# A change to a kernel

A Trainium2 kernel in Tile for eight cores. Each change is traced through the code before it is run; then its result is given, and at the end why.

## The inputs

From the reference program:

~~~python
kernel_name = 'mk_seq_postln_d1_jaxref_r8_ab09dc'
~~~

The reference program's inputs, by name, type and shape, before any split over the cores:

~~~text
L0_attn_hidden_states: bfloat16 [16, 512, 128]
L0_attn_Wq: bfloat16 [128, 128]
L0_attn_Wk: bfloat16 [128, 128]
L0_attn_Wv: bfloat16 [128, 128]
L0_attn_Wb: bfloat16 [128, 16]
L0_attn_Wo: bfloat16 [128, 128]
L0_attn_ln1: bfloat16 [128]
L0_attn_ln2: bfloat16 [128]
L0_attn_Wg: bfloat16 [128, 512]
L0_attn_Wu: bfloat16 [128, 512]
L0_attn_Wd: bfloat16 [512, 128]
L0_ffn_weight_fp8: bfloat16 [128, 128]
L0_ffn_bias: bfloat16 [128]
L0_ffn_input_scale: bfloat16 [1]
L0_ffn_weight_scale: bfloat16 [1]
~~~

## The kernel

This version passes the check below.

~~~python
import ml_dtypes
import numpy as np
from concourse import mybir
import concourse.bass as bass
OP = mybir.AluOpType
AF = mybir.ActivationFunctionType
AX = mybir.AxisListType
PE, ACT, DVE, POOL = (getattr(mybir.EngineType, n) for n in ("PE", "Activation", "DVE", "Pool"))
BF = mybir.dt.bfloat16
FH = mybir.dt.float16
F32 = mybir.dt.float32
I32 = mybir.dt.int32
NB = 2
T = 16
C = 64
CB_ = 32
POFF = [sum((15 - r) * C for r in range(s)) for s in range(16)]
QOFF = [sum(2 * (16 - 2 * r) * C for r in range(s)) for s in range(9)]
PN = 120 * C
QN = 144 * C
def input_shard_spec():
    return {"L0_attn_hidden_states": (("core_a", "core_b", "hbm"), None, None)}
def _consts():
    p = np.arange(128)
    eye = np.eye(128, dtype=np.float32)
    blk = (p[:, None] // 8 == p[None, :] // 8).astype(np.float32)
    i4 = (p[:, None] % 32 == np.arange(32)[None, :]).astype(np.float32)
    sm = ((p[:, None] // 8) % 4 == np.arange(32)[None, :] // 8).astype(np.float32)
    pm = (p[:, None] // 32 == np.arange(128)[None, :] // 32).astype(np.float32)
    cm = (p[:, None] % 8 == np.arange(8)[None, :]).astype(np.float32)
    ck = np.repeat(cm, 128, axis=1)
    qm = (p[:, None] // 32 == np.arange(4)[None, :]).astype(np.float32)
    first = np.concatenate([eye, blk, i4, sm, pm, -eye], 1)
    return first.astype(ml_dtypes.bfloat16), ck.astype(ml_dtypes.bfloat16), np.concatenate([cm, qm], 1)
def kernel(tc, ins, outs):
    nc = tc.nc
    ve, sc, pe, gp, sy = nc.vector, nc.scalar, nc.tensor, nc.gpsimd, nc.sync
    i = {k.replace("L0_", ""): v for k, v in ins.items()}
    cmat, cmask, cvec = _consts()
    cmat_d, cmask_d, cvec_d = (nc.inline_tensor(a, name=n) for a, n in ((cmat, "cmat"), (cmask, "cmask"), (cvec, "cvec")))
    with tc.sbuf_pool(name="sb", bufs=1) as sb, tc.sbuf_pool(name="wk", bufs=2) as wk, \
            tc.psum_pool(name="mm", bufs=4) as pmm, tc.psum_pool(name="big", bufs=1) as pbig:
        def tl(name, shape, dt=FH, tag=None):
            return sb.tile(shape, dt, name=name, tag=tag or name)
        def mm(dt=F32):
            return pmm.tile([128, 512], dt, name="mm", tag="mm")
        def bank(k, shape):
            return pbig.tile(shape, F32, name="big", tag=f"big{k}")
        x = tl("x", [128, 2, NB, 2, 128], BF)
        xv = i["attn_hidden_states"].rearrange("b (h p j) d -> b p h (j d)", h=2, j=2)
        xo = lambda b: x[:, :, b].rearrange("p h j d -> p h (j d)")
        sy.dma_start(out=xo(0), in_=xv[0])
        sc.dma_start(out=xo(1), in_=xv[1])
        CB = tl("CB", [128, cmat.shape[1]], BF)
        gp.dma_start(out=CB[:], in_=cmat_d[:, :])
        def load(name, shape, src, eng, dt=BF):
            t = tl(name, shape, dt)
            eng.dma_start(out=t[:], in_=src)
            return t
        wk_ = load("wk_", [128, 128], i["attn_Wk"][:, :], sy)
        ln1 = load("ln1", [128, 1], i["attn_ln1"][:].unsqueeze(1), gp)
        wq = load("wq", [128, 128], i["attn_Wq"][:, :], sy)
        wb = load("wb", [128, 16], i["attn_Wb"][:, :], gp)
        wv = load("wv", [128, 128], i["attn_Wv"][:, :], sy)
        CV = load("CV", [128, 12], cvec_d[:, :], sy, F32)
        CK = load("CK", [128, 1024], cmask_d[:, :], sy)
        ln2 = load("ln2", [128, 1], i["attn_ln2"][:].unsqueeze(1), sy)
        wo = load("wo", [128, 128], i["attn_Wo"][:, :], sy)
        wg = load("wg", [128, 512], i["attn_Wg"][:, :], sy)
        wu = load("wu", [128, 512], i["attn_Wu"][:, :], sy)
        wd = load("wd", [128, 4, 128], i["attn_Wd"].rearrange("(j p) d -> p j d", p=128), sy)
        w8 = load("w8", [128, 128], i["ffn_weight_fp8"][:, :], sy)
        bias = load("bias", [128, 128], i["ffn_bias"][:].unsqueeze(0).to_broadcast([128, 128]), sy)
        isc = load("isc", [128, 1], i["ffn_input_scale"][:].unsqueeze(0).to_broadcast([128, 1]), sy)
        wsc = load("wsc", [128, 1], i["ffn_weight_scale"][:].unsqueeze(0).to_broadcast([128, 1]), sy)
        def const(name, v, n=1):
            t = tl(name, [128, n], F32)
            ve.memset(t[:], v)
            return t
        eps6, half, warm = const("eps6", 1e-6), const("half", -0.5, 4), const("warm", 0.0)
        sc.activation(warm[:], eps6[:], AF.Sqrt)
        hot = tl("hot", [128, 512], BF)
        ve.memset(hot[:], 0.0)
        spin = mm()
        for _ in range(10):
            pe.matmul(spin[:], lhsT=hot[:, :128], rhs=hot[:], start=True, stop=True)
        l1f, l2f, isf, iinv, osc = (tl(n, [128, 1], F32) for n in ("l1f", "l2f", "isf", "iinv", "osc"))
        CH = tl("CH", [128, 576])
        ve.tensor_copy(CH[:], CB[:])
        CKH = tl("CKH", [128, 8, 128])
        idh, oneh, i4h, smh = CH[:, 0:128], CH[:, 128:256], CH[:, 256:288], CH[:, 288:320]
        padm, nidh = CH[:, 320:448].rearrange("p (g k) -> p g k", g=4), CH[:, 448:576]
        idb, oneb = CB[:, 0:128], CB[:, 128:256]
        ve.tensor_copy(l1f[:], ln1[:])
        wbx = tl("wbx", [128, 16, 8], BF)
        w8T = tl("w8T", [128, 128], BF)
        def late_params():
            gp.tensor_copy(CKH[:].rearrange("p c d -> p (c d)"), CK[:])
            ve.tensor_copy(l2f[:], ln2[:])
            ve.tensor_copy(isf[:], isc[:])
            ve.reciprocal(iinv[:], isf[:])
            ve.tensor_tensor(osc[:], isf[:], wsc[:], OP.mult)
            pw = mm(BF)
            pe.transpose(pw[:, 0:128], w8[:], idb)
            sc.copy(w8T[:], pw[:, 0:128])
        def rsqrt(out, v, eps, scale, n, name):
            u = tl(name, [128, n], F32)
            ve.tensor_scalar(u[:], v, scale, eps, OP.mult, OP.add)
            gp.tensor_tensor(out, u[:], half[:, :n], OP.pow)
        fl = lambda a: a.rearrange("p t c -> p (t c)")
        part = lambda a, b: a.rearrange("p t (h b c) -> p b t h c", h=2, b=NB)[:, b]
        own = lambda a: a.rearrange("p (t h c) -> p t h c", t=T, h=2)
        X, K = tl("X", [128, T, 3, C]), tl("K", [128, T, C])
        vs, nb_ = tl("vs", [128, T, C], tag="s0"), tl("nb", [128, T, C], tag="s1")
        nk, r2k, rq = tl("nk", [128, T, C], tag="s2"), tl("r2k", [128, T, C], F32, tag="s3"), tl("rq", [128, T, C])
        V, c_ = tl("V", [128, T, C], tag="s4"), tl("c", [128, T, C], F32)
        PK, GK = tl("PK", [128, PN], tag="PK"), tl("GK", [128, PN], tag="GK")
        PQ, GQ = tl("PQ", [128, QN], tag="PQ"), tl("GQ", [128, QN])
        for k in range(8):
            o = QOFF[k] + (16 - 2 * k) * C
            gp.memset(PQ[:, o:o + C], 0.0)
        ss, r1 = tl("ss", [128, 4, NB], F32), tl("r1", [128, 4, NB], F32)
        last = {}
        def squares(b):
            for j in range(4):
                xj = x[:, j // 2, b, j % 2, :]
                sqx = wk.tile([128, 128], BF, name="sqx")
                sc.activation(sqx[:], xj, AF.Square, accum_out=ss[:, j, b:b + 1])
            sc.activation(r1[:, :, b], ss[:, :, b], AF.Sqrt, bias=eps6[:], scale=1.0 / 128)
            ve.reciprocal(r1[:, :, b], r1[:, :, b])
        def front(b):
            xh = tl(f"xh{b}", [128, 4, 128])
            pt = mm(FH)
            xt = tl(f"xt{b}", [128, T, CB_])
            for h in range(2):
                for j in (2 * h, 2 * h + 1):
                    ve.tensor_scalar(xh[:, j, :], x[:, h, b, j % 2, :], r1[:, j, b:b + 1], None, OP.mult)
                    pe.transpose(pt[:, 128 * j:128 * j + 128], xh[:, j, :], idh)
                ve.tensor_scalar(xt[:, :, 16 * h:16 * h + 16].rearrange("p (q j) c -> p j c q", j=2),
                                 pt[:, 256 * h:256 * h + 256].rearrange("p (j c q) -> p j c q", j=2, q=8),
                                 l1f[:], None, OP.mult)
            yield
            def proj(w, o, f, sc_=1.0):
                p = mm()
                pe.matmul(p[:], lhsT=w, rhs=fl(xt[:]), start=True, stop=True)
                sc.activation(o, own(p[:]), f, scale=sc_)
            def norm(s_):
                sq = wk.tile([128, 512], BF, name="sq", tag="sq")
                ve.tensor_tensor(own(sq[:]), s_, s_, OP.mult)
                p = mm()
                pe.matmul(p[:], lhsT=oneb, rhs=sq[:], start=True, stop=True)
                rt = wk.tile([128, 512], F32, name="rt", tag=f"rt{b}")
                sc.activation(rt[:], p[:], AF.Ln, bias=eps6[:])
                return rt
            proj(wk_[:], part(K[:], b), AF.Silu)
            yield
            proj(wq[:], part(X[:, :, 2, :], b), AF.Silu)
            yield
            proj(wv[:], part(vs[:], b), AF.Silu)
            yield
            th = tl(f"th{b}", [128, 512])
            proj(wbx[:].rearrange("p h d -> p (h d)"), own(th[:]), AF.Tanh, 0.5)
            last[b] = ve.tensor_scalar(part(nb_[:], b), own(th[:]), -0.5, -0.5, OP.mult, OP.add)
            yield
            rtk = norm(part(K[:], b))
            yield
            rtq = norm(part(X[:, :, 2, :], b))
            yield
            sc.activation(part(r2k[:], b), own(rtk[:]), AF.Exp, scale=-1.0)
            yield
            sc.activation(part(nk[:], b), own(rtk[:]), AF.Exp, scale=0.5)
            yield
            sc.activation(part(rq[:], b), own(rtq[:]), AF.Exp, scale=-0.5)
            yield
        def pk_row(r, eng):
            m = 15 - r
            eng.tensor_tensor(PK[:, POFF[r]:POFF[r] + m * C].rearrange("p (t c) -> p t c", c=C), K[:, r + 1:, :],
                              K[:, r, :].unsqueeze(1).to_broadcast([128, m, C]), OP.mult)
        def gram(P, G, k):
            p = mm()
            pe.matmul(p[:], lhsT=oneh, rhs=P[:, k:k + 512], start=True, stop=True)
            sc.copy(G[:, k:k + 512], p[:])
        def pq_row(r):
            m = T - r
            o = QOFF[r // 2] + (r % 2) * (m + 2) * C
            gp.tensor_tensor(PQ[:, o:o + m * C].rearrange("p (t c) -> p t c", c=C), X[:, r:, 2, :],
                             K[:, r, :].unsqueeze(1).to_broadcast([128, m, C]), OP.mult)
        def by_tokens(o, src, j0, n):
            kj = wk.tile([128, 4, T, 8], FH, name="kj")
            ve.tensor_copy(kj[:, :n], src[:, :, 8 * j0:8 * (j0 + n)].rearrange("p t (j c) -> p j t c", c=8))
            pt = mm(FH)
            for j in range(n):
                pe.transpose(pt[:, 128 * j:128 * j + 128], kj[:, j].rearrange("p t c -> p (t c)"), idh)
            sc.copy(o[:, j0:j0 + n].rearrange("p j d -> p (j d)"), pt[:, :128 * n])
        kt, km = tl("kt", [128, 8, 128]), tl("km", [128, 8, 8, 128])
        def mask_k(c, h):
            ve.tensor_scalar(km[:, 4 * h:4 * h + 4, c, :], kt[:, 4 * h:4 * h + 4], CV[:, c:c + 1], None, OP.mult)
        def init():
            for k in range(2):
                ts = slice(8 * k, 8 * k + 8)
                a = bank(k, [128, 8, 2, C])
                acc.append(a)
                ve.tensor_tensor(V[:, ts], vs[:, ts], nk[:, ts], OP.mult)
                for q in range(2):
                    t4 = slice(8 * k + 4 * q, 8 * k + 4 * q + 4)
                    pe.matmul(a[:, 4 * q:4 * q + 4, 0, :], lhsT=nidh, rhs=V[:, t4], start=True, stop=True)
                    pe.matmul(a[:, 4 * q:4 * q + 4, 1, :], lhsT=idh, rhs=K[:, t4], start=False, stop=True, skip_group_check=True)
                ve.tensor_tensor(c_[:, ts], nb_[:, ts], r2k[:, ts], OP.mult)
        acc = []
        fill = [(c, h) for h in range(2) for c in range(8)]
        def solve():
            gk, gq = 2 * 512, 0
            for r in range(T):
                n = 15 - r
                ve.tensor_tensor(X[:, r, 0:2, :], acc[r // 8][:, r % 8],
                                 c_[:, r, :].unsqueeze(1).to_broadcast([128, 2, C]), OP.mult)
                if r == T - 1:
                    break
                g = GK[:, POFF[r]:POFF[r] + n * C].rearrange("p (t c) -> p t c", c=C)
                tm = tl(f"tm{r}_", [128, n, 2, C], tag=f"tm{r % 2}_")
                def prod(lo, hi):
                    ve.tensor_tensor(tm[:, lo:hi], g[:, lo:hi].unsqueeze(2).to_broadcast([128, hi - lo, 2, C]),
                                     X[:, r, 0:2, :].unsqueeze(1).to_broadcast([128, hi - lo, 2, C]), OP.mult)
                def add(t0, t1):
                    pe.matmul(acc[t0 // 8][:, t0 % 8:t0 % 8 + t1 - t0], lhsT=idh, rhs=tm[:, t0 - r - 1:t1 - r - 1],
                              start=False, stop=True, skip_group_check=True)
                prod(0, 1)
                add(r + 1, r + 2)
                if n > 1:
                    prod(1, n)
                    cuts = sorted({r + 2, 4, 8, 12, 16} & set(range(r + 2, 17)))
                    for t0, t1 in zip(cuts[:-1], cuts[1:]):
                        add(t0, t1)
                while gk < PN and gk < POFF[min(r + 3, 15)]:
                    gram(PK, GK, gk)
                    gk += 512
                if r >= 4:
                    for _ in range(2):
                        if gq < QN:
                            gram(PQ, GQ, gq)
                            gq += 512
                for _ in range(0 if r < 2 else 1 if r < 6 else 2):
                    if fill:
                        mask_k(*fill.pop(0))
        wt, ut, um = tl("wt", [128, 8, 128]), tl("ut", [128, 8, 128]), tl("um", [128, 8, 8, 128])
        S4 = tl("S4", [128, C, 32])
        ap, sf = tl("ap", [128, C, 4, 32], tag="PK"), tl("sf", [128, C, 4, 32], tag="GK")
        sp = []
        def mask_u(j, eng):
            eng.tensor_tensor(um[:, j], ut[:, j, :].unsqueeze(1).to_broadcast([128, 8, 128]), CKH[:], OP.mult)
        def block(j, split=False):
            p = mm()
            for g in range(4):
                o, gs = p[32 * g:32 * g + 32, :256], slice(32 * g, 32 * g + 32)
                pe.matmul(o, lhsT=wt[:, j, gs], rhs=km[:, j, :, gs], start=True, stop=True,
                          tile_position=(0, 32 * g), skip_group_check=True)
                pe.matmul(o, lhsT=CH[:, gs], rhs=i4h.unsqueeze(1).to_broadcast([128, 8, 32]), start=False, stop=True,
                          tile_position=(0, 32 * g), skip_group_check=True)
            for g in range(4):
                gs = slice(32 * g, 32 * g + 32)
                pe.matmul(sp[j // 4][gs, 8 * (j % 4):8 * (j % 4) + 8, :], lhsT=kt[:, j, gs], rhs=um[:, j, :, gs],
                          start=(j % 2 == 0), stop=True, tile_position=(0, 32 * g), skip_group_check=True)
            for g in range(4):
                o, i_ = ap[:, 8 * j:8 * j + 8, g, :], p[:, :256].rearrange("p (c k) -> p c k", k=32)
                if split and g > 1:
                    ve.tensor_scalar(o, i_, CV[:, 8 + g:9 + g], None, OP.mult)
                else:
                    sc.activation(o, i_, AF.Copy, scale=CV[:, 8 + g:9 + g])
        at = lambda b, c: 32 * (c // 16) + 16 * b + c % 16
        def pad(b, c, eng):
            k = at(b, c)
            eng.tensor_tensor(sf[:, k:k + 4], S4[:, k:k + 4, :].unsqueeze(2).to_broadcast([128, 4, 4, 32]),
                              padm.unsqueeze(1).to_broadcast([128, 4, 4, 32]), OP.mult)
        def chain(b):
            for c in range(CB_ - 1):
                k, k1 = at(b, c), at(b, c + 1)
                with tc.high_priority():
                    if c:
                        pe.matmul(sp[c // 16][:, k % 32, :], lhsT=ap[:, k].rearrange("p g k -> p (g k)"), rhs=S4[:, k, :],
                                  start=False, stop=True, skip_group_check=True)
                    ve.tensor_tensor(S4[:, k1, :], sp[c // 16][:, k % 32, :], smh, OP.mult)
                if c % 4 == 3:
                    pad(b, c - 3, ve)
                yield
        ov = outs[0].rearrange("(r b) (h p j) d -> h b p r (j d)", b=NB, h=2, j=2)
        def tail(hh):
            cs = slice(32 * hh, 32 * hh + 32)
            if hh:
                for b in range(NB):
                    pad(b, 28, ve)
            ou = bank(hh, [128, NB, 2, T, 16])
            for b in range(NB):
                k = 32 * hh + 16 * b
                pe.matmul(ou[:, b, 0], lhsT=idh, rhs=X[:, :, 0, k:k + 16], start=True, stop=True)
            for c in range(16):
                for b in range(NB):
                    k = 32 * hh + 16 * b + c
                    pe.matmul(ou[:, b, :, :, c].rearrange("p k t -> p t k"), lhsT=sf[:, k].rearrange("p g k -> p (g k)"),
                              rhs=X[:, :, 1:3, k], start=False, stop=True, skip_group_check=True)
                if c % 4 == 3:
                    yield
            U = wk.tile([128, T, 32], FH, name="U")
            sc.copy(U[:].rearrange("p t (b c) -> p b t c", b=NB), ou[:, :, 0])
            yield
            for k in range(8):
                m = T - 2 * k
                pr = wk.tile([128, 2, m, 32], FH, name="pr")
                g = GQ[:, QOFF[k]:QOFF[k + 1]].rearrange("p (e t c) -> p e t c", e=2, c=C)
                ve.tensor_tensor(pr[:], g[:, :, :, cs], U[:, 2 * k:2 * k + 2, :].unsqueeze(2).to_broadcast([128, 2, m, 32]), OP.mult)
                for b in range(NB):
                    for e in range(2):
                        pe.matmul(ou[:, b, 1, 2 * k + e:], lhsT=idh, rhs=pr[:, e, e:, 16 * b:16 * b + 16],
                                  start=False, stop=True, skip_group_check=True)
                if k % 2:
                    yield
            oT = tl("oT", [128, NB, 2, 16, 8])
            for b in range(NB):
                tj = lambda a: a.rearrange("p (q j) c -> p j c q", j=2)
                ve.tensor_tensor(oT[:, b], tj(ou[:, b, 1]), tj(rq[:, :, 32 * hh + 16 * b:32 * hh + 16 * b + 16]), OP.mult)
            yield
            xs = x[:, hh].rearrange("p b j d -> p (b j) d")
            v4 = lambda a: a.rearrange("p (j d) -> p j d", j=4)
            f4 = lambda a: a.rearrange("p j d -> p (j d)")
            ph = mm()
            for j in range(4):
                pe.matmul(ph[:, 128 * j:128 * j + 128], lhsT=oT[:, j // 2, j % 2].rearrange("p c q -> p (c q)"),
                          rhs=wo[:], start=(j == 0), stop=True, skip_group_check=True)
            h = tl("h", [128, 4, 128], F32, "s0")
            ve.tensor_tensor(h[:], v4(ph[:]), xs, OP.add)
            ss, r2 = tl(f"ssh{hh}", [128, 4], F32), tl(f"r2{hh}", [128, 4], F32)
            for j in range(4):
                sqx = wk.tile([128, 128], BF, name="sqx")
                sc.activation(sqx[:], h[:, j, :], AF.Square, accum_out=ss[:, j:j + 1])
            yield
            rsqrt(r2[:], ss[:], 1e-6, 1.0 / 128, 4, f"r2u{hh}")
            hx = tl("hx", [128, 4, 128], F32, "s2")
            gp.tensor_tensor(hx[:], h[:], xs, OP.add)
            yield
            y = tl("y", [128, 4, 128])
            pt = mm(FH)
            for j in range(4):
                sc.activation(y[:, j, :], h[:, j, :], AF.Copy, scale=r2[:, j:j + 1])
                pe.transpose(pt[:, 128 * j:128 * j + 128], y[:, j, :], idh)
            yT = tl("yT", [128, 512])
            sc.activation(yT[:], pt[:], AF.Copy, scale=l2f[:])
            yield
            a = tl("a", [128, 4, 512], BF, "s3")
            for f in range(4):
                pg, pu = mm(), mm()
                pe.matmul(pg[:], lhsT=wg[:, 128 * f:128 * f + 128], rhs=yT[:], start=True, stop=True)
                pe.matmul(pu[:], lhsT=wu[:, 128 * f:128 * f + 128], rhs=yT[:], start=True, stop=True)
                sg = wk.tile([128, 512], F32, name="sg")
                sc.activation(sg[:], pg[:], AF.Silu)
                ve.tensor_tensor(a[:, f, :], pu[:], sg[:], OP.mult)
                yield
            pd = mm()
            for j in range(4):
                for f in range(4):
                    pe.matmul(pd[:, 128 * j:128 * j + 128], lhsT=a[:, f, 128 * j:128 * j + 128], rhs=wd[:, f, :],
                              start=(j == 0 and f == 0), stop=True, skip_group_check=True)
            z = tl("z", [128, 4, 128], F32, "s4")
            ve.tensor_tensor(z[:], v4(pd[:]), hx[:], OP.add)
            yield
            def moments(z, name, inv=None):
                st, mv, rs, nm = (tl(f"{name}{q}{hh}", [128, 4] + n, F32) for q, n in (("st", [6]), ("mv", [2]), ("rs", []), ("nm", [])))
                for j in range(4):
                    ve.bn_stats(st[:, j, :], z[:, j, :])
                for j in range(4):
                    ve.bn_aggr(mv[:, j, :], st[:, j, :])
                rsqrt(rs[:], mv[:, :, 1], 1e-5, 1.0, 4, f"{name}u{hh}")
                if inv is not None:
                    ve.tensor_scalar(rs[:], rs[:], inv, None, OP.mult)
                ve.scalar_tensor_tensor(nm[:], mv[:, :, 0], -1.0, rs[:], OP.mult, OP.mult)
                return rs, nm
            rs, nm = moments(z, "l1", iinv[:])
            yield
            x1 = tl("x1", [128, 4, 128], F32, "s1")
            for j in range(4):
                sc.activation(x1[:, j, :], z[:, j, :], AF.Identity, scale=rs[:, j:j + 1], bias=nm[:, j:j + 1])
            xc, ex, xq = tl("xc", [128, 512], F32), tl("ex", [128, 512], F32), tl("xq", [128, 512])
            ve.tensor_scalar(xc[:], f4(x1[:]), 448.0, -448.0, OP.min, OP.max)
            ve.tensor_scalar(ex[:].bitcast(I32), xc[:].bitcast(I32), 0x7F800000, None, OP.bitwise_and)
            ve.tensor_scalar(ex[:], ex[:], 2.0 ** -6, 1.5 * 2.0 ** 20, OP.max, OP.mult)
            ve.tensor_tensor(xc[:], xc[:], ex[:], OP.add)
            ve.tensor_tensor(xq[:], xc[:], ex[:], OP.subtract)
            xb1 = tl("xb1", [128, 4, 128], F32)
            gp.tensor_scalar(xb1[:], x1[:], isf[:], 0.0, OP.mult, OP.add)
            gp.tensor_tensor(xb1[:], xb1[:], bias[:].unsqueeze(1).to_broadcast([128, 4, 128]), OP.add)
            yield
            pt = mm(FH)
            for j in range(4):
                pe.transpose(pt[:, 128 * j:128 * j + 128], xq[:, 128 * j:128 * j + 128], idh)
            xqT = tl("xqT", [128, 512])
            sc.copy(xqT[:], pt[:])
            po = mm()
            for j in range(4):
                pe.matmul(po[:, 128 * j:128 * j + 128], lhsT=xqT[:, 128 * j:128 * j + 128], rhs=w8T[:],
                          start=(j == 0), stop=True, skip_group_check=True)
            z2 = tl("z2", [128, 4, 128], F32)
            ve.scalar_tensor_tensor(z2[:], v4(po[:]), osc[:], xb1[:], OP.mult, OP.add)
            yield
            rs, nm = moments(z2, "l2")
            yield
            mine = tl(f"mine{hh}", [128, 512], BF)
            for j in range(4):
                sc.activation(mine[:, 128 * j:128 * j + 128], z2[:, j, :], AF.Identity, scale=rs[:, j:j + 1], bias=nm[:, j:j + 1])
            yield
            ev = tl(f"ev{hh}", [128, 8, 512], BF, tag=("PQ", "km")[hh])
            with tc.collective(replica_groups=[list(range(8))], shared_outs=[ev[:]], sems=1) as cc:
                (recv,) = cc.sems
                cc.remote_dma_broadcast_einops(ev[:], mine[:], remote_sem=recv, repeat="R p f -> S p R f")
                cc.wait_inc(recv, 16, acquire=[ev[:]])
            for b in range(NB):
                (sy if b else sc).dma_start(out=ov[hh, b], in_=ev[:, :, 256 * b:256 * b + 256])
        def run(gens):
            gens = list(gens)
            while gens:
                for g in list(gens):
                    if next(g, gens) is gens:
                        gens.remove(g)
        for b in range(NB):
            squares(b)
        gp.tensor_copy(wbx[:], wb[:].unsqueeze(2).to_broadcast([128, 16, 8]))
        run(front(b) for b in range(NB))
        for r in range(10, 15):
            pk_row(r, gp)
        for r in range(T):
            pq_row(r)
        for r in (0, 1):
            pk_row(r, ve)
        for k in range(2):
            gram(PK, GK, 512 * k)
        by_tokens(kt, K, 0, 4)
        by_tokens(kt, K, 4, 4)
        for r in range(2, 10):
            pk_row(r, ve)
        init()
        for _ in range(4):
            mask_k(*fill.pop(0))
        with tc.issue_after(last[1].ins):
            late_params()
        solve()
        chains = [chain(b) for b in range(NB)]
        with tc.manual_schedule(engines={PE}):
            ve.memset(S4[:, 0, :], 0.0)
            ve.memset(S4[:, 16, :], 0.0)
            by_tokens(ut, X[:, :, 0, :], 0, 4)
            by_tokens(wt, X[:, :, 1, :], 0, 4)
            mask_u(0, ve)
            mask_u(2, ve)
            by_tokens(ut, X[:, :, 0, :], 4, 4)
            by_tokens(wt, X[:, :, 1, :], 4, 4)
            for j in range(4, 8):
                mask_u(j, gp)
            sp += [bank(k, [128, 32, 32]) for k in range(2)]
            block(0, True)
            block(2, True)
            mask_u(1, ve)
            mask_u(3, ve)
            for c in range(17):
                for g in chains:
                    next(g)
                if c in (1, 3, 7, 9, 13, 14):
                    block({1: 1, 3: 3, 7: 4, 9: 6, 13: 5, 14: 7}[c])
        back = [tail(0)]
        for c in range(17, CB_ - 1):
            for g in chains:
                next(g)
            for g in list(back):
                if next(g, back) is back:
                    back.remove(g)
        run(back + [tail(1)])
~~~

## The check

Each version is built for the chip and then run in the instruction-level simulator with its race detector on. The run must end, and the outputs must be finite and agree with the reference within bounds. A version can fail by a data race, a semaphore race, a deadlock, NaN or inf, wrong values, a read of memory that it has not written, or a refusal by the build. The simulator fills memory that was never written with NaN and refuses most reads of bytes that still belong to an earlier tile. Tile gives a tile its slot at its first write; tiles of one tag take their slots in the order in which the code first writes them, while other ready work may be reordered; a deadlock over slots is found when the kernel is built.

## Change 1, to the kernel above

~~~diff
--- before.py
+++ after.py
@@ -193,27 +193,33 @@
                 pe.transpose(pt[:, 128 * j:128 * j + 128], kj[:, j].rearrange("p t c -> p (t c)"), idh)
             sc.copy(o[:, j0:j0 + n].rearrange("p j d -> p (j d)"), pt[:, :128 * n])
         kt, km = tl("kt", [128, 8, 128]), tl("km", [128, 8, 8, 128])
+        fill = [(c, 0) for c in range(8)]
+        def mask_kp(j):
+            gp.tensor_tensor(km[:, j], kt[:, j, :].unsqueeze(1).to_broadcast([128, 8, 128]), CKH[:], OP.mult)
         def mask_k(c, h):
             ve.tensor_scalar(km[:, 4 * h:4 * h + 4, c, :], kt[:, 4 * h:4 * h + 4], CV[:, c:c + 1], None, OP.mult)
+        acc = []
         def init():
             for k in range(2):
                 ts = slice(8 * k, 8 * k + 8)
-                a = bank(k, [128, 8, 2, C])
+                ve.tensor_tensor(V[:, ts], vs[:, ts], nk[:, ts], OP.mult)
+                ve.tensor_tensor(c_[:, ts], nb_[:, ts], r2k[:, ts], OP.mult)
+            for q in range(4):
+                a = bank(q, [128, 4, 2, C])
                 acc.append(a)
-                ve.tensor_tensor(V[:, ts], vs[:, ts], nk[:, ts], OP.mult)
-                for q in range(2):
-                    t4 = slice(8 * k + 4 * q, 8 * k + 4 * q + 4)
-                    pe.matmul(a[:, 4 * q:4 * q + 4, 0, :], lhsT=nidh, rhs=V[:, t4], start=True, stop=True)
-                    pe.matmul(a[:, 4 * q:4 * q + 4, 1, :], lhsT=idh, rhs=K[:, t4], start=False, stop=True, skip_group_check=True)
-                ve.tensor_tensor(c_[:, ts], nb_[:, ts], r2k[:, ts], OP.mult)
-        acc = []
-        fill = [(c, h) for h in range(2) for c in range(8)]
+                tq = lambda t: t.rearrange("p (i q) c -> p q i c", q=4)[:, q]
+                pe.matmul(a[:, :, 0, :], lhsT=nidh, rhs=tq(V[:]), start=True, stop=True)
+                pe.matmul(a[:, :, 1, :], lhsT=idh, rhs=tq(K[:]), start=False, stop=True, skip_group_check=True)
         def solve():
             gk, gq = 2 * 512, 0
+            later = []
             for r in range(T):
                 n = 15 - r
-                ve.tensor_tensor(X[:, r, 0:2, :], acc[r // 8][:, r % 8],
+                ve.tensor_tensor(X[:, r, 0:2, :], acc[r % 4][:, r // 4],
                                  c_[:, r, :].unsqueeze(1).to_broadcast([128, 2, C]), OP.mult)
+                for f in later:
+                    f()
+                later = []
                 if r == T - 1:
                     break
                 g = GK[:, POFF[r]:POFF[r] + n * C].rearrange("p (t c) -> p t c", c=C)
@@ -221,27 +227,31 @@
                 def prod(lo, hi):
                     ve.tensor_tensor(tm[:, lo:hi], g[:, lo:hi].unsqueeze(2).to_broadcast([128, hi - lo, 2, C]),
                                      X[:, r, 0:2, :].unsqueeze(1).to_broadcast([128, hi - lo, 2, C]), OP.mult)
-                def add(t0, t1):
-                    pe.matmul(acc[t0 // 8][:, t0 % 8:t0 % 8 + t1 - t0], lhsT=idh, rhs=tm[:, t0 - r - 1:t1 - r - 1],
+                def add(t0, k, tm=tm, r=r):
+                    pe.matmul(acc[t0 % 4][:, t0 // 4:t0 // 4 + k], lhsT=idh,
+                              rhs=tm[:, t0 - r - 1:t0 - r + 4 * (k - 1)] if k == 1 else tm[:, bass.DynSlice(t0 - r - 1, k, step=4)],
                               start=False, stop=True, skip_group_check=True)
                 prod(0, 1)
-                add(r + 1, r + 2)
+                add(r + 1, 1)
                 if n > 1:
                     prod(1, n)
-                    cuts = sorted({r + 2, 4, 8, 12, 16} & set(range(r + 2, 17)))
-                    for t0, t1 in zip(cuts[:-1], cuts[1:]):
-                        add(t0, t1)
-                while gk < PN and gk < POFF[min(r + 3, 15)]:
-                    gram(PK, GK, gk)
-                    gk += 512
-                if r >= 4:
-                    for _ in range(2):
-                        if gq < QN:
-                            gram(PQ, GQ, gq)
-                            gq += 512
-                for _ in range(0 if r < 2 else 1 if r < 6 else 2):
-                    if fill:
-                        mask_k(*fill.pop(0))
+                    for t0 in (r + 2, r + 3, r + 4):
+                        if t0 < T:
+                            add(t0, (T - 1 - t0) // 4 + 1)
+                    if r + 5 < T:
+                        later.append(lambda t0=r + 5, add=add: add(t0, (T - 1 - t0) // 4 + 1))
+                for _ in range(2):
+                    if gk < PN:
+                        gram(PK, GK, gk)
+                        gk += 512
+                    elif gq < QN:
+                        gram(PQ, GQ, gq)
+                        gq += 512
+                if r >= 3 and fill:
+                    mask_k(*fill.pop(0))
+            while gq < QN:
+                gram(PQ, GQ, gq)
+                gq += 512
         wt, ut, um = tl("wt", [128, 8, 128]), tl("ut", [128, 8, 128]), tl("um", [128, 8, 8, 128])
         S4 = tl("S4", [128, C, 32])
         ap, sf = tl("ap", [128, C, 4, 32], tag="PK"), tl("sf", [128, C, 4, 32], tag="GK")
@@ -258,7 +268,7 @@
                           tile_position=(0, 32 * g), skip_group_check=True)
             for g in range(4):
                 gs = slice(32 * g, 32 * g + 32)
-                pe.matmul(sp[j // 4][gs, 8 * (j % 4):8 * (j % 4) + 8, :], lhsT=kt[:, j, gs], rhs=um[:, j, :, gs],
+                pe.matmul(sp[j // 2][gs, 8 * (j % 2):8 * (j % 2) + 8, :], lhsT=kt[:, j, gs], rhs=um[:, j, :, gs],
                           start=(j % 2 == 0), stop=True, tile_position=(0, 32 * g), skip_group_check=True)
             for g in range(4):
                 o, i_ = ap[:, 8 * j:8 * j + 8, g, :], p[:, :256].rearrange("p (c k) -> p c k", k=32)
@@ -273,142 +283,148 @@
                               padm.unsqueeze(1).to_broadcast([128, 4, 4, 32]), OP.mult)
         def chain(b):
             for c in range(CB_ - 1):
-                k, k1 = at(b, c), at(b, c + 1)
+                k, k1, q = at(b, c), at(b, c + 1), sp[2 * (c // 16) + b]
                 with tc.high_priority():
                     if c:
-                        pe.matmul(sp[c // 16][:, k % 32, :], lhsT=ap[:, k].rearrange("p g k -> p (g k)"), rhs=S4[:, k, :],
+                        pe.matmul(q[:, c % 16, :], lhsT=ap[:, k].rearrange("p g k -> p (g k)"), rhs=S4[:, k, :],
                                   start=False, stop=True, skip_group_check=True)
-                    ve.tensor_tensor(S4[:, k1, :], sp[c // 16][:, k % 32, :], smh, OP.mult)
+                    ve.tensor_tensor(S4[:, k1, :], q[:, c % 16, :], smh, OP.mult)
                 if c % 4 == 3:
                     pad(b, c - 3, ve)
                 yield
         ov = outs[0].rearrange("(r b) (h p j) d -> h b p r (j d)", b=NB, h=2, j=2)
-        def tail(hh):
-            cs = slice(32 * hh, 32 * hh + 32)
+        mine = [tl(f"mine{hh}", [128, NB, 256], BF) for hh in range(2)]
+        F32S = ("h", "hx", "z", "x1", "xc", "ex", "xb1", "z2")
+        FHS = ("oT", "y", "yT", "xq", "xqT", "a")
+        OLD = dict(h="s0", hx="s2", z="s4", x1="s1", a="s3")
+        bufs = {}
+        def tail_bufs(hh):
             if hh:
-                for b in range(NB):
-                    pad(b, 28, ve)
-            ou = bank(hh, [128, NB, 2, T, 16])
-            for b in range(NB):
-                k = 32 * hh + 16 * b
-                pe.matmul(ou[:, b, 0], lhsT=idh, rhs=X[:, :, 0, k:k + 16], start=True, stop=True)
+                w, v = tl("w32", [128, 4096], F32, "um"), tl("w16", [128, 8192], FH, "km")
+            for n, k in enumerate(F32S):
+                bufs[k, hh] = w[:, 512 * n:512 * n + 512] if hh else tl(k, [128, 512], F32, OLD.get(k))[:]
+            for n, k in enumerate(FHS):
+                m = 2048 if k == "a" else 512
+                bufs[k, hh] = v[:, 512 * n:512 * n + m] if hh else tl(k, [128, m], FH, OLD.get(k))[:]
+        def tail(b, hh):
+            k0 = 32 * hh + 16 * b
+            cs = slice(k0, k0 + 16)
+            buf = lambda k: bufs[k, hh].rearrange("p (b f) -> p b f", b=NB)[:, b]
+            j2 = lambda a: a.rearrange("p (j d) -> p j d", j=2)
+            if hh:
+                pad(b, 28, ve)
+            ou = bank(2 * hh + b, [128, 2, T, 16])
+            pe.matmul(ou[:, 0], lhsT=idh, rhs=X[:, :, 0, cs], start=True, stop=True)
             for c in range(16):
-                for b in range(NB):
-                    k = 32 * hh + 16 * b + c
-                    pe.matmul(ou[:, b, :, :, c].rearrange("p k t -> p t k"), lhsT=sf[:, k].rearrange("p g k -> p (g k)"),
-                              rhs=X[:, :, 1:3, k], start=False, stop=True, skip_group_check=True)
-                if c % 4 == 3:
+                k = k0 + c
+                pe.matmul(ou[:, :, :, c].rearrange("p k t -> p t k"), lhsT=sf[:, k].rearrange("p g k -> p (g k)"),
+                          rhs=X[:, :, 1:3, k], start=False, stop=True, skip_group_check=True)
+                if c % 8 == 7:
                     yield
-            U = wk.tile([128, T, 32], FH, name="U")
-            sc.copy(U[:].rearrange("p t (b c) -> p b t c", b=NB), ou[:, :, 0])
+            U = wk.tile([128, T, 16], FH, name="U", tag=f"U{b}")
+            sc.copy(U[:], ou[:, 0])
             yield
             for k in range(8):
                 m = T - 2 * k
-                pr = wk.tile([128, 2, m, 32], FH, name="pr")
+                pr = wk.tile([128, 2, m, 16], FH, name="pr", tag=f"pr{b}")
                 g = GQ[:, QOFF[k]:QOFF[k + 1]].rearrange("p (e t c) -> p e t c", e=2, c=C)
-                ve.tensor_tensor(pr[:], g[:, :, :, cs], U[:, 2 * k:2 * k + 2, :].unsqueeze(2).to_broadcast([128, 2, m, 32]), OP.mult)
-                for b in range(NB):
-                    for e in range(2):
-                        pe.matmul(ou[:, b, 1, 2 * k + e:], lhsT=idh, rhs=pr[:, e, e:, 16 * b:16 * b + 16],
-                                  start=False, stop=True, skip_group_check=True)
+                ve.tensor_tensor(pr[:], g[:, :, :, cs], U[:, 2 * k:2 * k + 2, :].unsqueeze(2).to_broadcast([128, 2, m, 16]), OP.mult)
+                for e in range(2):
+                    pe.matmul(ou[:, 1, 2 * k + e:], lhsT=idh, rhs=pr[:, e, e:], start=False, stop=True, skip_group_check=True)
                 if k % 2:
                     yield
-            oT = tl("oT", [128, NB, 2, 16, 8])
-            for b in range(NB):
-                tj = lambda a: a.rearrange("p (q j) c -> p j c q", j=2)
-                ve.tensor_tensor(oT[:, b], tj(ou[:, b, 1]), tj(rq[:, :, 32 * hh + 16 * b:32 * hh + 16 * b + 16]), OP.mult)
-            yield
-            xs = x[:, hh].rearrange("p b j d -> p (b j) d")
-            v4 = lambda a: a.rearrange("p (j d) -> p j d", j=4)
-            f4 = lambda a: a.rearrange("p j d -> p (j d)")
+            oT = j2(buf("oT"))
+            tj = lambda a: a.rearrange("p (q j) c -> p j c q", j=2)
+            ve.tensor_tensor(oT.rearrange("p j (c q) -> p j c q", q=8), tj(ou[:, 1]), tj(rq[:, :, cs]), OP.mult)
+            yield
+            xs = x[:, hh, b]
             ph = mm()
-            for j in range(4):
-                pe.matmul(ph[:, 128 * j:128 * j + 128], lhsT=oT[:, j // 2, j % 2].rearrange("p c q -> p (c q)"),
-                          rhs=wo[:], start=(j == 0), stop=True, skip_group_check=True)
-            h = tl("h", [128, 4, 128], F32, "s0")
-            ve.tensor_tensor(h[:], v4(ph[:]), xs, OP.add)
-            ss, r2 = tl(f"ssh{hh}", [128, 4], F32), tl(f"r2{hh}", [128, 4], F32)
-            for j in range(4):
+            for j in range(2):
+                pe.matmul(ph[:, 128 * j:128 * j + 128], lhsT=oT[:, j], rhs=wo[:], start=(j == 0), stop=True, skip_group_check=True)
+            h = j2(buf("h"))
+            ve.tensor_tensor(h, j2(ph[:, :256]), xs, OP.add)
+            ss, r2 = tl(f"ssh{b}{hh}", [128, 2], F32), tl(f"r2{b}{hh}", [128, 2], F32)
+            for j in range(2):
                 sqx = wk.tile([128, 128], BF, name="sqx")
                 sc.activation(sqx[:], h[:, j, :], AF.Square, accum_out=ss[:, j:j + 1])
             yield
-            rsqrt(r2[:], ss[:], 1e-6, 1.0 / 128, 4, f"r2u{hh}")
-            hx = tl("hx", [128, 4, 128], F32, "s2")
-            gp.tensor_tensor(hx[:], h[:], xs, OP.add)
-            yield
-            y = tl("y", [128, 4, 128])
+            rsqrt(r2[:], ss[:], 1e-6, 1.0 / 128, 2, f"r2u{b}{hh}")
+            hx = j2(buf("hx"))
+            gp.tensor_tensor(hx, h, xs, OP.add)
+            yield
+            y = j2(buf("y"))
             pt = mm(FH)
-            for j in range(4):
+            for j in range(2):
                 sc.activation(y[:, j, :], h[:, j, :], AF.Copy, scale=r2[:, j:j + 1])
                 pe.transpose(pt[:, 128 * j:128 * j + 128], y[:, j, :], idh)
-            yT = tl("yT", [128, 512])
-            sc.activation(yT[:], pt[:], AF.Copy, scale=l2f[:])
-            yield
-            a = tl("a", [128, 4, 512], BF, "s3")
+            yT = buf("yT")
+            sc.activation(yT, pt[:, :256], AF.Copy, scale=l2f[:])
+            yield
+            a = buf("a").rearrange("p (f t) -> p f t", f=4)
             for f in range(4):
-                pg, pu = mm(), mm()
-                pe.matmul(pg[:], lhsT=wg[:, 128 * f:128 * f + 128], rhs=yT[:], start=True, stop=True)
-                pe.matmul(pu[:], lhsT=wu[:, 128 * f:128 * f + 128], rhs=yT[:], start=True, stop=True)
-                sg = wk.tile([128, 512], F32, name="sg")
-                sc.activation(sg[:], pg[:], AF.Silu)
-                ve.tensor_tensor(a[:, f, :], pu[:], sg[:], OP.mult)
+                pg = mm()
+                pe.matmul(pg[:, :256], lhsT=wg[:, 128 * f:128 * f + 128], rhs=yT, start=True, stop=True)
+                pe.matmul(pg[:, 256:], lhsT=wu[:, 128 * f:128 * f + 128], rhs=yT, start=False, stop=True, skip_group_check=True)
+                sg = wk.tile([128, 256], F32, name="sg", tag=f"sg{b}")
+                sc.activation(sg[:], pg[:, :256], AF.Silu)
+                ve.tensor_tensor(a[:, f, :], pg[:, 256:], sg[:], OP.mult)
                 yield
             pd = mm()
-            for j in range(4):
+            for j in range(2):
                 for f in range(4):
                     pe.matmul(pd[:, 128 * j:128 * j + 128], lhsT=a[:, f, 128 * j:128 * j + 128], rhs=wd[:, f, :],
                               start=(j == 0 and f == 0), stop=True, skip_group_check=True)
-            z = tl("z", [128, 4, 128], F32, "s4")
-            ve.tensor_tensor(z[:], v4(pd[:]), hx[:], OP.add)
+            z = j2(buf("z"))
+            ve.tensor_tensor(z, j2(pd[:, :256]), hx, OP.add)
             yield
             def moments(z, name, inv=None):
-                st, mv, rs, nm = (tl(f"{name}{q}{hh}", [128, 4] + n, F32) for q, n in (("st", [6]), ("mv", [2]), ("rs", []), ("nm", [])))
-                for j in range(4):
+                st, mv, rs, nm = (tl(f"{name}{q}{b}{hh}", [128, 2] + n, F32) for q, n in (("st", [6]), ("mv", [2]), ("rs", []), ("nm", [])))
+                for j in range(2):
                     ve.bn_stats(st[:, j, :], z[:, j, :])
-                for j in range(4):
+                for j in range(2):
                     ve.bn_aggr(mv[:, j, :], st[:, j, :])
-                rsqrt(rs[:], mv[:, :, 1], 1e-5, 1.0, 4, f"{name}u{hh}")
+                rsqrt(rs[:], mv[:, :, 1], 1e-5, 1.0, 2, f"{name}u{b}{hh}")
                 if inv is not None:
                     ve.tensor_scalar(rs[:], rs[:], inv, None, OP.mult)
                 ve.scalar_tensor_tensor(nm[:], mv[:, :, 0], -1.0, rs[:], OP.mult, OP.mult)
                 return rs, nm
             rs, nm = moments(z, "l1", iinv[:])
             yield
-            x1 = tl("x1", [128, 4, 128], F32, "s1")
-            for j in range(4):
+            x1 = j2(buf("x1"))
+            for j in range(2):
                 sc.activation(x1[:, j, :], z[:, j, :], AF.Identity, scale=rs[:, j:j + 1], bias=nm[:, j:j + 1])
-            xc, ex, xq = tl("xc", [128, 512], F32), tl("ex", [128, 512], F32), tl("xq", [128, 512])
-            ve.tensor_scalar(xc[:], f4(x1[:]), 448.0, -448.0, OP.min, OP.max)
-            ve.tensor_scalar(ex[:].bitcast(I32), xc[:].bitcast(I32), 0x7F800000, None, OP.bitwise_and)
-            ve.tensor_scalar(ex[:], ex[:], 2.0 ** -6, 1.5 * 2.0 ** 20, OP.max, OP.mult)
-            ve.tensor_tensor(xc[:], xc[:], ex[:], OP.add)
-            ve.tensor_tensor(xq[:], xc[:], ex[:], OP.subtract)
-            xb1 = tl("xb1", [128, 4, 128], F32)
-            gp.tensor_scalar(xb1[:], x1[:], isf[:], 0.0, OP.mult, OP.add)
-            gp.tensor_tensor(xb1[:], xb1[:], bias[:].unsqueeze(1).to_broadcast([128, 4, 128]), OP.add)
+            xc, ex, xq = buf("xc"), buf("ex"), buf("xq")
+            ve.tensor_scalar(xc, buf("x1"), 448.0, -448.0, OP.min, OP.max)
+            ve.tensor_scalar(ex.bitcast(I32), xc.bitcast(I32), 0x7F800000, None, OP.bitwise_and)
+            ve.tensor_scalar(ex, ex, 2.0 ** -6, 1.5 * 2.0 ** 20, OP.max, OP.mult)
+            ve.tensor_tensor(xc, xc, ex, OP.add)
+            ve.tensor_tensor(xq, xc, ex, OP.subtract)
+            xb1 = j2(buf("xb1"))
+            gp.tensor_scalar(xb1, x1, isf[:], 0.0, OP.mult, OP.add)
+            gp.tensor_tensor(xb1, xb1, bias[:].unsqueeze(1).to_broadcast([128, 2, 128]), OP.add)
             yield
             pt = mm(FH)
-            for j in range(4):
+            for j in range(2):
                 pe.transpose(pt[:, 128 * j:128 * j + 128], xq[:, 128 * j:128 * j + 128], idh)
-            xqT = tl("xqT", [128, 512])
-            sc.copy(xqT[:], pt[:])
+            xqT = buf("xqT")
+            sc.copy(xqT, pt[:, :256])
             po = mm()
-            for j in range(4):
+            for j in range(2):
                 pe.matmul(po[:, 128 * j:128 * j + 128], lhsT=xqT[:, 128 * j:128 * j + 128], rhs=w8T[:],
                           start=(j == 0), stop=True, skip_group_check=True)
-            z2 = tl("z2", [128, 4, 128], F32)
-            ve.scalar_tensor_tensor(z2[:], v4(po[:]), osc[:], xb1[:], OP.mult, OP.add)
+            z2 = j2(buf("z2"))
+            ve.scalar_tensor_tensor(z2, j2(po[:, :256]), osc[:], xb1, OP.mult, OP.add)
             yield
             rs, nm = moments(z2, "l2")
             yield
-            mine = tl(f"mine{hh}", [128, 512], BF)
-            for j in range(4):
-                sc.activation(mine[:, 128 * j:128 * j + 128], z2[:, j, :], AF.Identity, scale=rs[:, j:j + 1], bias=nm[:, j:j + 1])
-            yield
-            ev = tl(f"ev{hh}", [128, 8, 512], BF, tag=("PQ", "km")[hh])
+            for j in range(2):
+                sc.activation(mine[hh][:, b, 128 * j:128 * j + 128], z2[:, j, :], AF.Identity, scale=rs[:, j:j + 1], bias=nm[:, j:j + 1])
+            yield
+        def gather(hh):
+            ev = tl(f"ev{hh}", [128, 8, 512], BF, tag=("PQ", "GQ")[hh])
             with tc.collective(replica_groups=[list(range(8))], shared_outs=[ev[:]], sems=1) as cc:
                 (recv,) = cc.sems
-                cc.remote_dma_broadcast_einops(ev[:], mine[:], remote_sem=recv, repeat="R p f -> S p R f")
+                cc.remote_dma_broadcast_einops(ev[:], mine[hh][:].rearrange("p b f -> p (b f)"), remote_sem=recv, repeat="R p f -> S p R f")
                 cc.wait_inc(recv, 16, acquire=[ev[:]])
             for b in range(NB):
                 (sy if b else sc).dma_start(out=ov[hh, b], in_=ev[:, :, 256 * b:256 * b + 256])
@@ -435,10 +451,12 @@
         for r in range(2, 10):
             pk_row(r, ve)
         init()
-        for _ in range(4):
+        for _ in range(3):
             mask_k(*fill.pop(0))
         with tc.issue_after(last[1].ins):
             late_params()
+        for j in range(4, 8):
+            mask_kp(j)
         solve()
         chains = [chain(b) for b in range(NB)]
         with tc.manual_schedule(engines={PE}):
@@ -452,7 +470,7 @@
             by_tokens(wt, X[:, :, 1, :], 4, 4)
             for j in range(4, 8):
                 mask_u(j, gp)
-            sp += [bank(k, [128, 32, 32]) for k in range(2)]
+            sp += [bank(k, [128, 16, 32]) for k in range(4)]
             block(0, True)
             block(2, True)
             mask_u(1, ve)
@@ -462,11 +480,22 @@
                     next(g)
                 if c in (1, 3, 7, 9, 13, 14):
                     block({1: 1, 3: 3, 7: 4, 9: 6, 13: 5, 14: 7}[c])
-        back = [tail(0)]
+        tail_bufs(0)
+        back = [tail(b, 0) for b in range(NB)]
         for c in range(17, CB_ - 1):
             for g in chains:
                 next(g)
+            for g in back:
+                next(g)
+        tail_bufs(1)
+        front2 = [tail(b, 1) for b in range(NB)]
+        while front2 or back:
+            for g in list(front2):
+                if next(g, back) is back:
+                    front2.remove(g)
             for g in list(back):
-                if next(g, back) is back:
+                if next(g, front2) is front2:
                     back.remove(g)
-        run(back + [tail(1)])
+                    if not back:
+                        gather(0)
+        gather(1)
~~~

### Trace

1. The diff, in order.
- `fill` shrinks to eight (c, 0) pairs. New `mask_kp(j)` on gpsimd writes `km[:, j]` from `kt` and `CKH`.
- `init`: `acc` becomes four one-bank tiles, tags big0..big3, with time t at bank t%4, row t//4.
- `solve`: strided `add` through `bass.DynSlice`, a deferred list `later`, two grams per trip, one mask from r=3, and a closing GQ loop.
- `block` and `chain`: `sp` becomes four banks.
- `tail` is split per (b, hh), with buffers from `tail_bufs`: for hh=1, `w32` on tag um and `w16` on tag km. `pg` holds both products in one bank, and `a` becomes fp16.
- `gather(hh)` is separate, with ev1 on tag GQ. The driver loops are changed.

2. PSUM space. `mm` takes 4 slots of 2 KiB. `[128,4,2,64]`, `[128,16,32]` and `[128,2,16,16]` in F32 are each 512 words, or one bank. 4+4=8 banks, which fits.

3. `init` bits. In bank q, `a[:, :, 0, :]` with start=True clears the bank and sets 256 columns. `a[:, :, 1, :]` with start=False finds clear bits and overwrites. The Trainium skill (PSUM) states this overwrite rule. All 512 bits are then set. The rows of `tq` are t=q, q+4, q+8, q+12, matching `acc[r % 4][:, r // 4]`. V is written for both halves before the loop over q.

4. Is every (r, t) update made once?
- r=0: add(1,1); t0=2 gives k=13//4+1=4 (2,6,10,14), with tm indices 1,5,9,13; t0=3 gives k=4 (3,7,11,15); t0=4 gives k=3 (4,8,12); later t0=5 gives k=3 (5,9,13). All fifteen are covered, at most 512 columns each, and the last index is 14 of n=15.
- r=7: 8; 9,13; 10,14; 11,15; later 12. Complete.
- r=10: later t0=15, run at r=11. r=14: add(15,1) only.

The deferred t=r+5 is needed four trips after it is issued. The lambda binds `t0` and `add`, and `add` binds `tm` and `r`, so late binding does no harm.

5. Does `later` outlive tm's slot? Tags are tm0_/tm1_, one slot each. Trip r's deferred read is issued at r+1 before that trip's `tl`, and the tag is reused at r+2. No cycle arises.

6. Does GK arrive in time? Two chunks exist beforehand, then two per trip. Needed columns against available: r=0, 960/1024; r=1, 1856/2048; r=2, 2688/3072; r=3, 3456/4096; r=4, 4160/5120; r=6, 5376/7168. PN is 15 chunks, so 13 calls go to PK. The 30 calls leave 17 for PQ, and QN is 18 chunks. The closing `while gq < QN` makes the last one.

7. `km` coverage. Three masks come before `solve`, and five in trips 3..7, for j 0..3. `mask_kp` does j 4..7. `CKH` is written in `late_params()`, which the code places before the `mask_kp` loop. Its content `cm[p,c]` repeated 128 times equals CV[:, c], so values agree. gpsimd touches only SBUF here. The wait on that write across engines or Q7 cores is Tile's.

8. `sp`. Block j covers positions 8j..8j+7, bank j//2. Chain position at(b,c) lies in bank 2*(c//16)+b, column c%16. The even block of each bank starts it (0,2,4,6) before the odd one (1,3,5,7), so no later clear hits live sums. Column 8 is needed at c=8, with blocks 1 and 3 issued at c=1 and 3. Column 0 of banks 2 and 3 is needed at c=16, with blocks 4 and 6 issued at 7 and 9. Column 8 of those banks is needed at c=24, with blocks 5 and 7 issued at 13 and 14.

9. Bank reuse. ou(0,b) takes big0/big1 at c=17, and sp[0]/sp[1] are last read at c=15. ou(1,b) takes big2/big3 after c=30. In ou, start=True on half 0 clears the bank, and the X[:, :, 2] part of the first matmul at each c overwrites half 1. `pr` updates then accumulate with matching lengths 16-2k-e.

10. Pads. hh=0 uses positions padded at c=3..15. hh=1 uses pads at c=19,23,27 plus `pad(b, 28, ve)`. S4 for c=31 is written at c=30. All are written.

11. Generators. `tail` yields 2+1+4+1+1+1+1+4+1+1+1+1+1+1=21 times. The bare `next(g)` is called 14 times, so no StopIteration. `gather(0)` is reached once, when the second removal empties `back`. It follows both writes to mine[0].

12. Could shared rings cycle as back and front2 interleave? Each `mm` tile is written and evacuated inside one step. U{b} has two slots for hh=0 and hh=1. The pr{b} and sg{b} tiles are consumed in their own step. None is held across a yield while another is demanded.

13. Buffers. w32: 8·512=4096. w16: a starts at 2560 and ends at 4608 of 8192. um and km are last read by block 7 at c=14. GQ is last read before tail(…,1) ends, so ev1 follows. Halves by b are disjoint. Each buffer's half is written by its own tail before it is read.

14. `pg`: the first matmul clears the bank, and the second overwrites columns 256..511. ACT reads the low half, and DVE reads the high half only after needing `sg`. The two readers are ordered, so there is no bank conflict. fp16 `a` against bf16 `wd` is the same mix as `oT` against `wo`. SwiGLU products of normalised rows should stay in fp16 range.

15. SBUF in bytes. Pool sb: inputs, weights and small constants 11,360; CH, CKH, wbx, w8T 3,712; X through c_ 26,624; PK, GK, PQ, GQ 69,632; ss/r1, xh, xt, th 6,208; kt, km, wt, ut, um, S4 43,008; tm 7,424; mine 2,048; tail buffers 13,312; tail statistics 1,920. Sum 185,248. Pool wk: sqx 512, sq 2,048, rt 8,192, kj 2,048, U 2,048, pr 4,096, sg 4,096 = 23,040. Total 208,288 against about 212,800. It fits by about 4,500.

16. Weighing. No fault was found. The riskiest new access is the strided, deferred accumulation into `acc`. The default arguments and the reuse distance of tm's tag close it. What remains uncertain is how the builder takes `DynSlice(..., step=4)` and `bitcast` on a half buffer; the Trainium skill does not say. Both name in-range elements. The forecast is a pass.

Verdict before the run: it passes the check (chance of passing: 84 in 100).

### Result

The version passed the check.

## Why change 1 passed

A near version read memory that it had not written, or went out of bounds:

~~~text
concourse.bass_interp.WorkerFailure: Worker process crashed during simulation: 1 (exit code 1), 2 (exit code 1), 3 (exit code 1), 4 (exit code 1), 5 (exit code 1), 6 (exit code 1), 7 (exit code 1), 8 (exit code 1)
Worker 1 raised RuntimeError: Attempt to read data for sbuf tensor GQ_186 (id: 49) accessed memory that's partially uninitialized
(The other workers' errors are in this exception's `raised`, and on stderr.)
~~~

From that version to this one:

~~~diff
--- before.py
+++ after.py
@@ -250,4 +250,7 @@
                 if r >= 3 and fill:
                     mask_k(*fill.pop(0))
+            while gq < QN:
+                gram(PQ, GQ, gq)
+                gq += 512
         wt, ut, um = tl("wt", [128, 8, 128]), tl("ut", [128, 8, 128]), tl("um", [128, 8, 8, 128])
         S4 = tl("S4", [128, C, 32])
~~~

The change moves the GQ products of `solve`'s trips into one budget with the PK chunks: `for _ in range(2):` copies PK chunks first and PQ chunks only by `elif gq < QN:`. The break at `r == T - 1` leaves 15 trips, so 30 calls. `PN` is 120·64 = 7680, or 15 chunks; two are copied before `solve`, so 13 calls go to PK and 17 to PQ. `QN` is 144·64 = 9216, or 18 chunks. One chunk, columns 8704 to 9215, is left over, and `while gq < QN:` writes it.

The near version lacks only that loop. Its message names `GQ_186` as partially uninitialized. The only reader of `GQ` in the code is `ve.tensor_tensor(pr[:], g[:, :, :, cs], ...)` in `tail`: k=6 reads columns from 8448 to 8959 and crosses 8704, and k=7 reads 8960 to 9215, all unwritten. The message prints no instruction, so which k stopped the run is inferred: k=6 comes first, and it mixes written and unwritten columns, as "partially" says. The rule comes from the check's text and the message: bytes must be written before they are read.

The old kernel had no such gap: from r=4 to r=14 it allowed 22 PQ calls for 18 chunks, separate from the PK loop.

The other easy break, the stride-4 `add`, holds: each trip covers every later time once, and `add(t0, k, tm=tm, r=r)` binds the deferred tile.

The trace in hindsight. The forecast was right. Step 6 decided it: 13 + 17 = 30 calls against 18 PQ chunks, with the closing loop supplying the last, and the near version, without that loop, stops on `GQ`. Recounted: the row coverage of step 4, the 21 yields against 14 bare calls of step 11, and the total of 208,288 bytes in step 15 all agree. Step 16 ranked the deferred accumulation as riskiest; the near run points to step 6 instead. The pass settles its open doubts, that the builder takes `DynSlice(..., step=4)` and `bitcast` on a half buffer, and step 14's guess that fp16 `a` "should stay in fp16 range" on these inputs. Behaviour on a chip: not run.

To carry over. When filler work for two buffers is merged into one per-trip budget, count trips times calls against the chunks of both, stop at the loop's early break, and find the line that writes any remainder before its first reader.
